# Paced loading of the expert weights in the MoE phase: smaller pieces, one in flight, readiness announced per expert

A Trainium2 kernel in raw Bass, reviewed for correctness before it was run.

## The reference

~~~python
import numpy as np
import jax
import jax.numpy as jnp
def _softmax(x, axis=-1):
    return jax.nn.softmax(x, axis=axis)
def _gelu(x):
    return jax.nn.gelu(x, approximate=True)
def _silu(x):
    return jax.nn.silu(x)
def _sigmoid(x):
    return jax.nn.sigmoid(x)
def _layernorm(x, axis=-1, eps=1e-05):
    m = jnp.mean(x, axis=axis, keepdims=True)
    v = jnp.var(x, axis=axis, keepdims=True)
    return (x - m) / jnp.sqrt(v + eps)
def _scatter_add(tgt, idx, src, axis=0):
    return tgt.at[idx].add(src)
def _segment_sum(src, seg, n):
    return jax.ops.segment_sum(src, seg, n)
kernel_name = 'mk_xattn_ffn_d1_seqx_r4_cb5258'
def setup_inputs(seed: int=0):
    np.random.seed(seed)
    _w = jnp.asarray
    def _rec_inputs():
        import jax
        import jax.numpy as jnp
        _rk = jax.random.key(seed)
        x = 7.22e-05 + 1 * jax.random.normal(jax.random.fold_in(_rk, 1), (64, 128, 256), jnp.float32)
        _lenS = 128 - jax.random.randint(jax.random.fold_in(_rk, 7), (64,), 0, max(1, 128 // 4) + 1, jnp.int32)
        _lenS2 = 128 - jax.random.randint(jax.random.fold_in(_rk, 8), (64,), 0, max(1, 128 // 4) + 1, jnp.int32)
        _ctx_1024P = jax.random.normal(jax.random.fold_in(_rk, 11), (64, 16, 256), jnp.float32)
        _ctx_1024c = jax.random.dirichlet(jax.random.fold_in(_rk, 511), 0.3 * jnp.ones((16,), jnp.float32), (64, 128))
        _ctx_1024t = jnp.einsum('bsk,bkd->bsd', _ctx_1024c, _ctx_1024P)
        _ctx_1024t = _ctx_1024t * jax.lax.rsqrt(jnp.mean(jnp.square(_ctx_1024t)) + 1e-12) * 0.953939
        ctx_1024 = 4.13588e-05 + 0.999923 * (_ctx_1024t + 0.3 * jax.random.normal(jax.random.fold_in(_rk, 611), (64, 128, 256), jnp.float32))
        return (x, ctx_1024)
    x, ctx_1024 = _rec_inputs()
    def _L0_xattn_setup():
        import jax, jax.numpy as jnp
        import numpy as np
        import math
        B, S, D, H = (4, 512, 256, 16)
        DH = D // H
        def _split_heads(x):
            b, s, _ = x.shape
            return x.reshape(b, s, H, DH).transpose(0, 2, 1, 3)
        key = jax.random.key(seed)
        ks = jax.random.split(key, 12)
        sc = 1.0 / math.sqrt(D)
        return {'x_q': jax.random.normal(ks[0], (B, S, D), jnp.float32), 'x_kv': jax.random.normal(ks[1], (B, S, D), jnp.float32), 'W_q': jax.random.normal(ks[2], (D, D), jnp.float32) * sc, 'b_q': jnp.zeros((D,), jnp.float32), 'W_k': jax.random.normal(ks[3], (D, D), jnp.float32) * sc, 'b_k': jnp.zeros((D,), jnp.float32), 'W_v': jax.random.normal(ks[4], (D, D), jnp.float32) * sc, 'b_v': jnp.zeros((D,), jnp.float32), 'W_out': jax.random.normal(ks[5], (D, D), jnp.float32) * sc, 'b_out': jnp.zeros((D,), jnp.float32)}
    _L0_xattn_all = _L0_xattn_setup()
    _L0_xattn_in = {k: v for k, v in _L0_xattn_all.items() if k in ('W_q', 'b_q', 'W_k', 'b_k', 'W_v', 'b_v', 'W_out', 'b_out')}
    del _L0_xattn_all
    def _L0_ffn_setup():
        import jax, jax.numpy as jnp
        import numpy as np
        D = 256
        H = 512
        E = 8
        K = 2
        B, T = (4, 512)
        key = jax.random.key(seed)
        ks = jax.random.split(key, 7)
        s = 0.02
        return {'x': jax.random.normal(ks[0], (B, T, D), dtype=jnp.float32), 'W1': jax.random.normal(ks[1], (E, D, 2 * H), dtype=jnp.float32) * s, 'b1': jnp.zeros((E, 2 * H), dtype=jnp.float32), 'W2': jax.random.normal(ks[2], (E, H, D), dtype=jnp.float32) * s, 'b2': jnp.zeros((E, D), dtype=jnp.float32), 'Wr': jax.random.normal(ks[3], (D, E), dtype=jnp.float32) * s, 'br': jnp.zeros((E,), dtype=jnp.float32)}
    _L0_ffn_all = _L0_ffn_setup()
    _L0_ffn_in = {k: v for k, v in _L0_ffn_all.items() if k in ('W1', 'b1', 'W2', 'b2', 'Wr', 'br')}
    del _L0_ffn_all
    return {'x': x, 'ctx_1024': ctx_1024, 'L0_xattn_W_q': _L0_xattn_in['W_q'], 'L0_xattn_b_q': _L0_xattn_in['b_q'], 'L0_xattn_W_k': _L0_xattn_in['W_k'], 'L0_xattn_b_k': _L0_xattn_in['b_k'], 'L0_xattn_W_v': _L0_xattn_in['W_v'], 'L0_xattn_b_v': _L0_xattn_in['b_v'], 'L0_xattn_W_out': _L0_xattn_in['W_out'], 'L0_xattn_b_out': _L0_xattn_in['b_out'], 'L0_ffn_W1': _L0_ffn_in['W1'], 'L0_ffn_b1': _L0_ffn_in['b1'], 'L0_ffn_W2': _L0_ffn_in['W2'], 'L0_ffn_b2': _L0_ffn_in['b2'], 'L0_ffn_Wr': _L0_ffn_in['Wr'], 'L0_ffn_br': _L0_ffn_in['br']}
def reference(x, ctx_1024, L0_xattn_W_q, L0_xattn_b_q, L0_xattn_W_k, L0_xattn_b_k, L0_xattn_W_v, L0_xattn_b_v, L0_xattn_W_out, L0_xattn_b_out, L0_ffn_W1, L0_ffn_b1, L0_ffn_W2, L0_ffn_b2, L0_ffn_Wr, L0_ffn_br):
    import jax
    import jax.numpy as jnp
    def _L0_xattn_ref(x_q, x_kv, W_q, b_q, W_k, b_k, W_v, b_v, W_out, b_out):
        import jax, jax.numpy as jnp
        import numpy as np
        import math
        B, S, D, H = (4, 512, 256, 16)
        DH = D // H
        def _split_heads(x):
            b, s, _ = x.shape
            return x.reshape(b, s, H, DH).transpose(0, 2, 1, 3)
        q = x_q @ W_q.T + b_q
        k = x_kv @ W_k.T + b_k
        v = x_kv @ W_v.T + b_v
        qh, kh, vh = (_split_heads(q), _split_heads(k), _split_heads(v))
        scale = 1.0 / math.sqrt(DH)
        scores = jnp.einsum('bhqd,bhkd->bhqk', qh, kh) * scale
        attn = jax.nn.softmax(scores, axis=-1)
        ctx = jnp.einsum('bhqk,bhkd->bhqd', attn, vh)
        ctx = ctx.transpose(0, 2, 1, 3).reshape(x_q.shape[0], x_q.shape[1], D)
        return ctx @ W_out.T + b_out
    def _L0_ffn_ref(x, W1, b1, W2, b2, Wr, br):
        import jax, jax.numpy as jnp
        import numpy as np
        D = 256
        H = 512
        E = 8
        K = 2
        B, T = (4, 512)
        Bb, Tt, Dd = x.shape
        xf = x.reshape(-1, Dd)
        logits = xf @ Wr + br
        topk_val, topk_idx = jax.lax.top_k(logits, K)
        scores = jax.nn.softmax(topk_val, axis=-1)
        h = jnp.einsum('nd,edh->enh', xf, W1) + b1[:, None, :]
        a, g = jnp.split(h, 2, axis=-1)
        act = jax.nn.silu(a) * g
        out_e = jnp.einsum('enh,ehd->end', act, W2) + b2[:, None, :]
        out_ne = out_e.transpose(1, 0, 2)
        gathered = jnp.take_along_axis(out_ne, topk_idx[:, :, None], axis=1)
        out = jnp.sum(gathered * scores[:, :, None], axis=1)
        return out.reshape(Bb, Tt, Dd)
    x = x + _L0_xattn_ref(_layernorm(x, axis=-1), ctx_1024, L0_xattn_W_q, L0_xattn_b_q, L0_xattn_W_k, L0_xattn_b_k, L0_xattn_W_v, L0_xattn_b_v, L0_xattn_W_out, L0_xattn_b_out)
    x = x + _L0_ffn_ref(_layernorm(x, axis=-1), L0_ffn_W1, L0_ffn_b1, L0_ffn_W2, L0_ffn_b2, L0_ffn_Wr, L0_ffn_br)
    return x
_drawn_inputs = setup_inputs
def setup_inputs(seed=0):
    import zlib
    import numpy as np
    out = dict(_drawn_inputs(seed))
    spreads = {'L0_xattn_b_q': (0.0, 0.385),
     'L0_xattn_b_k': (0.0, 0.8),
     'L0_xattn_b_v': (0.0, 0.1),
     'L0_xattn_b_out': (0.0, 0.1),
     'L0_ffn_b1': (0.0, 0.8),
     'L0_ffn_b2': (0.0, 0.1),
     'L0_ffn_br': (0.0, 0.1)}
    factors = {'L0_ffn_W1': 3.476, 'L0_ffn_W2': 3.451}
    for name, (base, spread) in spreads.items():
        noise = np.random.default_rng([zlib.crc32(name.encode()), seed]).standard_normal(out[name].shape)
        drawn = base * np.exp(spread * noise) if base else spread * noise
        out[name] = jnp.asarray(drawn.astype(out[name].dtype))
    for name, factor in factors.items():
        out[name] = (out[name] * factor).astype(out[name].dtype)
    return out
~~~

## The kernel before

This version passed the check below.

Parts that the change does not touch are left out, as marked.

~~~python
from contextlib import ExitStack
import concourse.bass as bass
from concourse import mybir
F32 = mybir.dt.float32
F32R = mybir.dt.float32r
BF16 = mybir.dt.bfloat16
I32 = mybir.dt.int32
U32 = mybir.dt.uint32
ALU = mybir.AluOpType
ACT = mybir.ActivationFunctionType
AX_X = mybir.AxisListType.X
P = 128
D = 256
KC = D // P
H = 16
DH = D // H
E = 8
TOPK = 2
F = 512
FC = F // P
EPS = 1e-5
SCALE = DH ** -0.5
GB = 4
LB = 8
HC = 4
NCH = H // HC
TERMS_Q = (0, 0, 1, 1, 0, 2)
TERMS_K = (0, 1, 0, 1, 2, 0)
SCG = 16 * GB * TOPK
NSTK = 2 * len(TERMS_Q)
KS = len(TERMS_Q) * DH
ROW = 272
TOK, GATE = D, D + 1
C_ID, C_TRI, C_ONE, C_I8, C_BASE, C_THR, C_BLK, C_T8, C_P, C_END = 0, 128, 256, 384, 392, 400, 464, 608, 672, 673
def sizes(NB):
    T = NB * P
    REG = T + P
    NBLK = (T * TOPK + E * (P - 1)) // P
    return T, REG, NBLK
def moe_layer(nc, x, ctx_in, wqT, wkT, wvT, woT, bq, bk, bv, bo, w1, b1, w2, b2, wr, br, cst, out):
    NB = x.shape[0]
    T, REG, NBLK = sizes(NB)
    NI = NB // LB
    assert NB % LB == 0 and NI >= 3
    xs = nc.dram_tensor("routed_rows", (E * REG + P, ROW), F32, kind="Internal").ap()
    assert NB // GB == E * KC
    w1p = [nc.dram_tensor(f"w1_{n}_dram", (E * D, 2 * F), F32, kind="Internal").ap() for n in ("hi", "lo")]
    outer = ExitStack()
    with outer:
        def sem(name):
            return outer.enter_context(nc.semaphore(name))
        bank = [outer.enter_context(nc.psum_tensor(f"bank{i}", [P, 512], F32)) for i in range(8)]
        consts = outer.enter_context(nc.sbuf_tensor("consts", [P, C_END], F32))
        cm = outer.enter_context(nc.sbuf_tensor("routed_before", [P, GB + 1, E], BF16))
        ones_bf = outer.enter_context(nc.sbuf_tensor("ones_bf", [P, P], BF16))
# ... lines 56 to 58 left out
        attention(nc, sem, bank, consts, ident, ones_bf, cm, s_const, s_carry, NB, NI, REG, xs,
                  x, ctx_in, wqT, wkT, wvT, woT, bq, bk, bv, bo, wr, br, w1, w1p, cst, out)
        experts(nc, sem, bank, consts, ident, ones_bf, cm, T, REG, NBLK, xs, w1p, b1, w2, b2, out)
def attention(nc, sem, bank, consts, ident, ones_bf, cm, s_const, s_carry, NB, NI, REG, xs,
              x, ctx_in, wqT, wkT, wvT, woT, bq, bk, bv, bo, wr, br, w1, w1p, cst, out):
    parts_dram = nc.dram_tensor("qk_parts_dram", (2, 3, KC, P, GB * P), BF16, kind="Internal").ap()
    def real(i, j):
        return not isinstance(i, int) or 0 <= LB * i + j < NB
    def count(i, j, per=1, done=None):
        return i * (LB * per) + (j * per + (per if done is None else done))
    def groups(i, j, per=1):
        return i * (LB // GB * per) + (j // GB + 1) * per
# ... lines 71 to 74 left out
    with ExitStack() as ctx:
        def sb(name, shape, dt):
            return ctx.enter_context(nc.sbuf_tensor(name, shape, dt))
# ... lines 78 to 169 left out
        def take(eng, name):
            eng.sem_inc(s_took[name], 1)
        def run(eng, slot, before):
            before()
# ... lines 174 to 182 left out
        PROJ = {1: (("qk", 0), ("v", 0), ("qk", 1), ("v", 1)), 2: (("qk", 2), ("qk", 3), ("v", 2), ("v", 3))}
        def ahead(i, j, point, qk, v, xt):
            q, g1 = j % GB, (j // GB + 1) * GB
            if q in PROJ and real(i, g1):
                kind, n = PROJ[q][point]
                if kind == "qk":
                    qk(i, g1, n)
                else:
                    v(i, g1 + n)
            if q == 3 and point % 2 == 0 and real(i, g1 + GB):
# ... lines 193 to 195 left out
        def first_group(qk, v):
            for q in (1, 2):
                for kind, n in PROJ[q]:
                    if kind == "qk":
                        qk(0, 0, n)
                    else:
                        v(0, n)
        @block.sync
        def _(sp):
            def load_in(i, j):
                q = j % GB
                if real(i, j - GB):
                    sp.wait_ge(s_xn, groups(i, j - GB, 2) - (1 if q < 2 else 0))
                sp.dma_start(x_in[:, q, :], x[batch(i, j)]).then_inc(s_ldx[q], 16)
                if real(i, j - GB):
# ... lines 211 to 218 left out
            def load_stack(i, j, w):
# ... lines 220 to 224 left out
                sp.wait_ge(s_prt[w], groups(i, j, 16 * 2 * KC))
                for s, part in enumerate(terms):
                    sp.dma_start(stack[par][DH * s:DH * (s + 1), :, :],
                                 parts_dram[w, part].rearrange("c (h d) n -> d (c h) n", d=DH)).then_inc(s_stk, 16)
            def before():
                sp.dma_start(consts[:], cst).then_inc(s_const, 16)
                for n, w in enumerate((wqT, wkT, wvT, woT)):
                    sp.dma_start(w_in[:, n], w.rearrange("(c p) n -> p c n", p=P)).then_inc(s_w, 16)
                sp.dma_start(wrs[:], wr.rearrange("(c p) e -> p c e", p=P)).then_inc(s_w, 16)
                for n, b in enumerate((bq, bq, bk, bk)):
                    c = n % 2
                    sp.dma_start(bqk[:, n:n + 1], b[c * P:(c + 1) * P].rearrange("(p o) -> p o", o=1)).then_inc(s_w, 16)
                for c in range(KC):
                    sp.dma_start(bvc[:, c:c + 1], bv[c * P:(c + 1) * P].rearrange("(p o) -> p o", o=1)).then_inc(s_w, 16)
                for dst, b in ((bob, bo), (brb, br)):
                    sp.dma_start(dst[:], b.rearrange("(o n) -> o n", o=1).to_broadcast([P, b.shape[0]])).then_inc(s_w, 16)
                for q in range(GB):
                    load_in(0, q)
# ... lines 243 to 248 left out
            def slot(i, j):
# ... lines 250 to 270 left out
                if q == 3 and real(i, j):
                    sp.wait_ge(s_w1l, groups(i, j))
                    for part, src in enumerate((w1ch, w1c)):
                        sp.dma_start(w1p[part][bass.ds(group(i, j) * P, P), :], src).then_inc(s_w1s, 16)
                if q == 1 and real(i, g1):
                    store_parts(i, g1, 0)
# ... lines 277 to 294 left out
        def _(pe):
            mm = nc.tensor.matmul
            def split3(dst, a_hi, a_lo, b_hi, b_lo):
                n = len(a_hi)
                for c in range(n):
                    mm(dst, a_hi[c], b_hi[c], start=(c == 0), stop=False)
                    mm(dst, a_hi[c], b_lo[c], start=False, stop=False)
                    last = mm(dst, a_lo[c], b_hi[c], start=False, stop=(c == n - 1))
                return last
            def to_T(i, j):
                q = j % GB
                if q % 2 == 0:
                    pe.wait_ge(s_xn, groups(i, j, 2) - (1 if q == 0 else 0))
                pe.wait_ge(s_ldc[q], groups(i, j, 16))
                if q == 0:
                    if real(i, j - 1):
                        pe.wait_ge(s_v, count(i, j - 1))
                else:
                    pe.wait_ge(s_xl, count(i, j - 1))
                for c in range(2 * KC):
                    src = (xn if c < KC else c_in)[:, q, (c % KC) * P:(c % KC + 1) * P]
                    last = nc.tensor.transpose(bank[5][:, c * P:(c + 1) * P], src, ident)
                last.then_inc(s_xT, 1)
            def qk_proj(i, j, o):
                if o == 0:
                    pe.wait_ge(s_xl, count(i, j + GB - 1))
                elif o < 3:
                    pe.wait_ge(s_v, count(i, j + o - 1))
                else:
                    pe.wait_ge(s_r, groups(i, j, 4) - 4 + o)
                w, c0, src = (0 if o < 2 else 1), (o % 2) * P, (0 if o < 2 else KC)
                split3(bank[5][:, :],
                       [w_hi[:, w, c, c0:c0 + P] for c in range(KC)], [w_lo[:, w, c, c0:c0 + P] for c in range(KC)],
                       [t_hi[:, src + c, :] for c in range(KC)], [t_lo[:, src + c, :] for c in range(KC)]
                       ).then_inc(s_qk, 1)
            def v_proj(i, j):
                q = j % GB
                if q < 3:
                    pe.wait_ge(s_r, groups(i, j, 4) - (3, 2, 0)[q])
                else:
                    pe.wait_ge(s_v, count(i, j - 1))
                sl = slice(q * P, (q + 1) * P)
# ... lines 337 to 458 left out
        def _(act):
# ... lines 460 to 481 left out
            def ln1_norm(i, j):
                act.wait_ge(s_rs1, groups(i, j, 2) - (1 if j % GB == 0 else 0))
                for h in range(2):
                    if real(i, j + h - GB):
# ... lines 486 to 569 left out
        def _(dve):
            V = nc.vector
            def ln1_stats(i, j):
                n = groups(i, j, 2) - (1 if j % GB == 0 else 0)
                for h in range(2):
                    dve.wait_ge(s_ldx[j % GB + h], groups(i, j, 16))
# ... lines 576 to 695 left out
            def before():
                dve.sem_inc(s_free, LB)
                V.memset(va[:].rearrange("p b h d -> p (b h d)"), 0.0).then_inc(s_zero, 1)
                dve.wait_ge(s_zero, 1)
# ... lines 700 to 751 left out
                    V.bn_aggr(mv2[:, jj % 2, :], st2[:]).then_inc(s_mv2, 1)
                if real(i, j - 2):
                    dve.wait_ge(s_rs, count(i, j - 2))
                    if real(i, j - 3):
                        dve.wait_ge(s_t2, count(i, j - 3))
                    V.tensor_tensor(cn[:].rearrange("p (h d) -> p h d", h=H), psv[:, :, 0:DH],
                                    rs[:].rearrange("p (h o) -> p h o", o=1).to_broadcast([P, H, DH]), ALU.mult).then_inc(s_cn, 1)
                if real(i, jj):
                    dve.wait_ge(s_mv2, count(i, jj))
                    if real(i, jj - 1):
                        dve.wait_ge(s_rs2, count(i, jj - 1))
                    V.tensor_scalar(ve2[:], mv2[:, jj % 2, 1:2], EPS, None, ALU.add).then_inc(s_ve2, 1)
                routing(i, j, "cn")
                if real(i, j):
                    maxima(i, j, 2)
                ahead(i, j, 0, remainder, none, xT_lo)
                routing(i, j, 0)
                if real(i, j):
                    maxima(i, j, 3)
                routing(i, j, "max3")
                if real(i, j):
                    dve.wait_ge(s_mx, count(i, j, NCH))
                    if real(i, j - 1):
                        dve.wait_ge(s_mt, count(i, j - 1))
                    V.tensor_scalar(nm[:, 0, :], mx[:, j % 2, :], -1.0, None, ALU.mult).then_inc(s_nmh, 1)
                    dve.wait_ge(s_nmh, count(i, j))
                    V.scalar_tensor_tensor(nm[:, 1, :], mx[:, j % 2, :], -1.0, nm[:, 0, :], ALU.mult,
                                           ALU.subtract).then_inc(s_nm, 1)
                if real(i, j - 2):
                    dve.wait_ge(s_ch, count(i, j - 2))
                    for c in range(KC):
                        last = V.scalar_tensor_tensor(cl[:, c, :], bank[7][:, c * P:(c + 1) * P], bvc[:, c:c + 1],
                                                      ch[:, c, :].bitcast(F32), ALU.add, ALU.subtract)
                    last.then_inc(s_cl, 1)
                ahead(i, j, 1, remainder, none, xT_lo)
                routing(i, j, 1)
                if q == 2 and real(i, j):
                    dve.wait_ge(s_w1h, groups(i, j))
                    V.tensor_tensor(w1c.bitcast(F32R), w1c, w1ch, ALU.subtract).then_inc(s_w1l, 1)
                ahead(i, j, 2, remainder, none, xT_lo)
                if real(i, j - 3):
                    dve.wait_ge(s_lg, count(i, j - 3))
                    V.tensor_tensor(lg[:, (j - 3) % LB, :], bank[6][:, 0:E], brb[:], ALU.add).then_inc(s_lgt, 1)
                routing(i, j, 2)
                if q in (1, 2) and real(i, g1 + GB):
                    ln1_stats(i, g1 + GB + 2 * (q - 1))
                ahead(i, j, 3, remainder, none, xT_lo)
                routing(i, j, 3)
            run(dve, slot, before)
        @block.gpsimd
        def _(pool):
            G = nc.gpsimd
            def part2(i, j, o):
                pool.wait_ge(s_p1, groups(i, j, 4) - 3 + o)
                G.tensor_tensor(parts[:, o, 2, :], rem[:, o, :], parts[:, o, 1, :], ALU.subtract).then_inc(s_p2, 1)
            def rstd(s_ve, s_pr, s_done, n, ve, mean, half, minus, rstd, shift):
                pool.wait_ge(s_ve, n)
                G.tensor_tensor(minus, zero[:, 0:half], mean, ALU.subtract).then_inc(s_pr, 1)
                G.tensor_tensor(rstd, ve, mhalf[:, 0:half], ALU.pow).then_inc(s_pr, 1)
                pool.wait_ge(s_pr, 2 * n)
                G.tensor_tensor(shift, minus, rstd, ALU.mult).then_inc(s_done, 1)
            def rstd1(i, j):
                n = groups(i, j, 2) - (1 if j % GB == 0 else 0)
                if real(i, j - 2):
                    pool.wait_ge(s_xn, n - 1)
                rstd(s_ve1, s_pr1, s_rs1, n, ve1[:], mv1[:, :, 0], 2, nm1[:], rs1[:], nb1[:])
            def free_rows(i, j):
                pool.wait_ge(s_sc, count(i, j, 16 * TOPK))
                pool.sem_inc(s_free, 1)
            def scatter(i, j):
                for k in range(TOPK):
                    G.indirect_dma_start(out=xs[:, :],
                                         out_offset=bass.IndirectOffsetOnAxis(
                                             ap=dsti[:, (j // GB) % 2, j % GB, k:k + 1], axis=0),
                                         in_=xr[:, j % LB, :], in_offset=None).then_inc(s_sc, 16)
            def before():
                pool.wait_ge(s_set, 1)
                pool.wait_ge(s_w, 16 * 13)
                for h in range(4):
                    rstd1(0, 2 * h)
                for o in range(4):
                    part2(0, 0, o)
            def slot(i, j):
                q, g1 = j % GB, (j // GB + 1) * GB
                if q >= 2 and real(i, g1 + GB):
                    rstd1(i, g1 + GB + 2 * (q - 2))
                if real(i, j - 2):
                    jj = j - 2
                    pool.wait_ge(s_ldr[jj % 2], i * (LB // 2 * 16) + (jj // 2 + 1) * 16)
                    if real(i, jj - 2):
                        pool.wait_ge(s_x2, count(i, jj - 2))
                    G.tensor_tensor(xrb[:, jj % 2, :], xres[:, jj % 2, :], bob[:], ALU.add).then_inc(s_xb, 1)
                if real(i, j - 3):
                    jj, k = j - 3, (j - 3) % 2
                    if real(i, jj - 2):
                        pool.wait_ge(s_n2, count(i, jj - 2))
                    rstd(s_ve2, s_pr2, s_rs2, count(i, jj), ve2[:], mv2[:, k, 0:1], 1, nm2[:, k:k + 1],
                         rs2[:, k:k + 1], nb2[:, k:k + 1])
                if j > 0 and real(i, j - 9):
                    free_rows(i, j - 9)
                if q == 1 and real(i, g1):
                    part2(i, g1, 0)
                if q == 2 and real(i, g1):
                    part2(i, g1, 2)
                    part2(i, g1, 3)
                if real(i, j - 8):
                    pool.wait_ge(s_route, groups(i, j - 8))
                    take(pool, "pool")
                    scatter(i, j - 8)
                    if j == LB - 1:
                        free_rows(i, j - 8)
                if q == 1 and real(i, g1):
                    part2(i, g1, 1)
                if isinstance(i, int) and i == NI and j == GB:
                    for b in range(1, GB):
                        scatter(i, j - 8 + b)
            run(pool, slot, before)
            pool.wait_ge(s_sc, 16 * TOPK * NB)
def experts(nc, sem, bank, consts, ident, ones_bf, cm, T, REG, NBLK, xs, w1p, b1, w2, b2, out):
    U = 4
    NT = (NBLK + U - 1) // U * U
    NTH = T // P
    NB1 = E * 2 * F
    with ExitStack() as ctx:
        def sb(name, shape, dt):
            return ctx.enter_context(nc.sbuf_tensor(name, shape, dt))
        w1h = sb("w1_hi", [P, E * KC * 2 * F], F32R)
        w1l = sb("w1_lo", [P, E * KC * 2 * F], F32R)
        w2s = sb("w2_sb", [P, E * FC * D], F32)
        bp = sb("bias_parts", [P, NB1 + E * D], BF16)
        scratch = sb("table_scratch", [P, (E + 2) * NT], F32)
        bsp = sb("bias_split", [P, NB1 // P + E * D // P], F32)
        bpt = sb("bias_part_tiles", [P, 3, NB1 // P + E * D // P], BF16)
        sel3 = sb("three_ones", [P, P], BF16)
        cnt = sb("counts", [P, E], F32)
        nbk = sb("blocks_of", [P, E], F32)
        incl = sb("blocks_upto", [P, E], F32)
        flat = scratch[0:1, :]
        ej, st = (flat[:, (E + k) * NT:(E + k + 1) * NT] for k in range(2))
        tab = sb("tables", [1, 2, NT], I32)
        prow = sb("idle_at", [1, E], I32)
        prf = sb("idle_at_f", [1, E], F32)
        xb = sb("block_rows", [P, 2, ROW], F32)
        tk = sb("block_tokens", [P, U], I32)
        gt = sb("block_gates", [P, U], F32)
        pad = xb[:, 1, :]
        xh = sb("block_T_hi", [P, 2, KC * P], F32R)
        xl = sb("block_T_lo", [P, 2, KC * P], F32R)
        sa = sb("silu_a", [P, F], F32)
        ac = sb("act", [P, F], F32)
        aT = sb("act_T", [P, FC, P], F32)
        yg = sb("y_gated", [P, 2, D], F32)
        s_cnt = sem("counts_summed"); s_t = sem("table_step"); s_tab = sem("tables_done")
        s_bl = sem("biases_loaded"); s_bs = sem("bias_step"); s_bd = sem("bias_parts_placed"); s_bz = sem("bias_zeroed")
        s_we = [sem(f"expert{e}_loaded") for e in range(E)]; s_ready = sem("experts_ready")
        s_pad = sem("idle_rows_ready"); s_pd = sem("idle_rows_stored")
        s_ld = [sem(f"block_loaded{k}") for k in range(2)]
        s_meta = sem("block_meta_read"); s_xT = sem("block_T_done"); s_xh = sem("block_hi_done"); s_xl = sem("block_lo_done")
        s_a = sem("w1a_done"); s_g = sem("w1g_done"); s_sa = sem("silu_done"); s_ac = sem("act_done")
        s_at = sem("act_T_done"); s_aT = sem("act_T_copied"); s_y = sem("w2_done"); s_yg = sem("y_gated_done")
        s_add = sem("rows_added"); s_turn = sem("add_turns")
        block = ctx.enter_context(nc.Block())
        def turns(eng, first, slot, last):
            first()
            for u in range(U):
                slot(0, u)
            with eng.Fori(1, NT // U - 1) as i:
                for u in range(U):
                    slot(i, u)
            for u in range(U):
                slot(NT // U - 1, u)
            last(NT // U)
        def blk(i, u):
            return i * U + u
        def real(i, u):
            return not isinstance(i, int) or 0 <= i * U + u < NT
        def n(i, u):
            return i * U + (u + 1)
        def n2(i, u):
            return i * (U // 2 * 16) + (u // 2 + 1) * 16
        @block.sync
        def _(sp):
            sp.dma_start(bsp[:, 0:NB1 // P], b1.rearrange("e n -> (e n)").rearrange("(p n) -> p n", p=P)).then_inc(s_bl, 16)
            sp.dma_start(bsp[:, NB1 // P:], b2.rearrange("e n -> (e n)").rearrange("(p n) -> p n", p=P)).then_inc(s_bl, 16)
            for e in range(E):
                for dst, src in ((w1h, w1p[0]), (w1l, w1p[1])):
                    sp.dma_start(dst[:, e * KC * 2 * F:(e + 1) * KC * 2 * F].bitcast(F32).rearrange("p (c n) -> p c n", c=KC),
                                 src[e * D:(e + 1) * D, :].rearrange("(c p) n -> p c n", p=P)).then_inc(s_we[e], 16)
                sp.dma_start(w2s[:, e * FC * D:(e + 1) * FC * D].rearrange("p (c n) -> p c n", c=FC),
                             w2[e].rearrange("(c p) n -> p c n", p=P)).then_inc(s_we[e], 16)
                if e == 0:
                    sp.wait_ge(s_bs, 5)
                    sp.wait_ge(s_bz, 1)
                    for k in range(3):
                        sp.dma_start(bp[k:k + 1, 0:NB1].rearrange("o (p n) -> o p n", p=P),
                                     bpt[:, k, 0:NB1 // P]).then_inc(s_bd, 16)
                        sp.dma_start(bp[k:k + 1, NB1:].rearrange("o (p n) -> o p n", p=P),
                                     bpt[:, k, NB1 // P:]).then_inc(s_bd, 16)
            for e in range(E):
                sp.wait_ge(s_we[e], 48)
                sp.sem_inc(s_ready, 1)
        @block.tensor
        def _(pe):
            mm = nc.tensor.matmul
            mm(bank[0][:, 0:E], ones_bf[:], cm[:, GB, :], start=True, stop=True).then_inc(s_cnt, 1)
            pe.wait_ge(s_bd, 16 * 6)
            def to_T(i, u):
                pe.wait_ge(s_ld[u % 2], n2(i, u))
                if real(i, u - 1):
                    pe.wait_ge(s_xl, n(i, u - 1))
                for c in range(KC):
                    last = nc.tensor.transpose(bank[4][:, c * P:(c + 1) * P], xb[:, u % 2, c * P:(c + 1) * P], ident)
                last.then_inc(s_xT, 1)
            def up(i, u, e, half):
                bk = bank[2 * (u % 2) + half]
                for c in range(KC):
                    h, l = (t[:, u % 2, c * P:(c + 1) * P] for t in (xh, xl))
                    at = e * (KC * 2 * F) + (c * 2 * F + half * F)
                    mm(bk[:, :], h, w1h[:, bass.ds(at, F)], start=(c == 0), stop=False)
                    mm(bk[:, :], h, w1l[:, bass.ds(at, F)], start=False, stop=False)
                    mm(bk[:, :], l, w1h[:, bass.ds(at, F)], start=False, stop=False)
                return mm(bk[:, :], sel3[:], bp[:, bass.ds(e * (2 * F) + half * F, F)], start=False, stop=True)
            def act_T(i, u):
                pe.wait_ge(s_ac, n(i, u))
                if real(i, u - 1):
                    pe.wait_ge(s_aT, n(i, u - 1))
                for c in range(FC):
                    last = nc.tensor.transpose(bank[5][:, c * P:(c + 1) * P], ac[:, c * P:(c + 1) * P], ident)
                last.then_inc(s_at, 1)
            def down(i, u, e):
                pe.wait_ge(s_aT, n(i, u))
                if real(i, u - 2):
                    pe.wait_ge(s_yg, n(i, u - 2))
                bk = bank[6 + u % 2]
                for c in range(FC):
                    mm(bk[:, 0:D], aT[:, c, :], w2s[:, bass.ds(e * (FC * D) + c * D, D)], start=(c == 0), stop=False)
                mm(bk[:, 0:D], sel3[:], bp[:, bass.ds(e * D + NB1, D)], start=False, stop=True).then_inc(s_y, 1)
            def expert(i, u):
                return pe.value_load(tab[0:1, 0, bass.ds(blk(i, u), 1)], min_val=0, max_val=E - 1)
            def slot(i, u):
                if real(i, u - 1):
                    act_T(i, u - 1)
                if real(i, u + 1):
                    to_T(i, u + 1)
                pe.wait_ge(s_xl, n(i, u))
                e = expert(i, u)
                pe.wait_ge(s_ready, e + 1)
                if real(i, u - 2):
                    pe.wait_ge(s_sa, n(i, u - 2))
                up(i, u, e, 0).then_inc(s_a, 1)
                if real(i, u - 2):
                    pe.wait_ge(s_ac, n(i, u - 2))
                up(i, u, e, 1).then_inc(s_g, 1)
                if real(i, u - 1):
                    down(i, u - 1, expert(i, u - 1))
            def last(i):
                act_T(i, -1)
                down(i, -1, expert(i, -1))
            turns(pe, lambda: to_T(0, 0), slot, last)
        @block.scalar
        def _(act):
            def load(i, u):
                r = act.value_load(tab[0:1, 1, bass.ds(blk(i, u), 1)], min_val=0, max_val=E * REG)
                if real(i, u - 2):
                    act.wait_ge(s_xT, n(i, u - 2))
                    act.wait_ge(s_meta, n(i, u - 2))
                act.dma_start(xb[:, u % 2, :], xs[bass.ds(r, P), :]).then_inc(s_ld[u % 2], 16)
            def first():
                act.wait_ge(s_pad, 1)
                for e in range(E):
                    r = act.value_load(prow[0:1, e:e + 1], min_val=0, max_val=E * REG - P)
                    act.dma_start(xs[bass.ds(r, P), :], pad).then_inc(s_pd, 16)
                act.dma_start(xs[E * REG:E * REG + P, :], pad).then_inc(s_pd, 16)
                act.dma_start(out[T:T + P, :], pad[:, 0:D]).then_inc(s_pd, 16)
                act.wait_ge(s_pd, 16 * (E + 2))
                load(0, 0)
                load(0, 1)
                x_hi(0, 0)
            def x_hi(i, u):
                act.wait_ge(s_xT, n(i, u))
                if real(i, u - 2):
                    act.wait_ge(s_g, n(i, u - 2))
                nc.scalar.activation(xh[:, u % 2, :], bank[4][:, 0:D], ACT.Copy).then_inc(s_xh, 1)
            def slot(i, u):
                if real(i, u + 2):
                    load(i, u + 2)
                if real(i, u - 1):
                    act.wait_ge(s_at, n(i, u - 1))
                    if real(i, u - 2):
                        act.wait_ge(s_y, n(i, u - 2))
                    nc.scalar.activation(aT[:].rearrange("p c n -> p (c n)"), bank[5][:, :], ACT.Copy).then_inc(s_aT, 1)
                if real(i, u + 1):
                    x_hi(i, u + 1)
                act.wait_ge(s_a, n(i, u))
                if real(i, u - 1):
                    act.wait_ge(s_ac, n(i, u - 1))
                nc.scalar.activation(sa[:], bank[2 * (u % 2)][:, :], ACT.Silu).then_inc(s_sa, 1)
            def last(i):
                act.wait_ge(s_at, n(i, -1))
                act.wait_ge(s_y, n(i, -2))
                nc.scalar.activation(aT[:].rearrange("p c n -> p (c n)"), bank[5][:, :], ACT.Copy).then_inc(s_aT, 1)
            turns(act, first, slot, last)
        @block.vector
        def _(dve):
            V = nc.vector
            V.memset(sel3[:], 0.0).then_inc(s_t, 1)
            V.memset(pad, 0.0).then_inc(s_t, 1)
            dve.wait_ge(s_t, 2)
            V.memset(sel3[0:3, :], 1.0)
            steps = [2]
            def step(ins):
                steps[0] += 1
                ins.then_inc(s_t, 1)
                dve.wait_ge(s_t, steps[0])
            V.tensor_scalar(pad[:, TOK:TOK + 1].bitcast(I32), consts[:, C_P:C_P + 1], float(T), None, ALU.add)
            dve.wait_ge(s_cnt, 1)
            step(V.tensor_copy(cnt[:], bank[0][:, 0:E]))
            scr = scratch[:, 0:E * NTH].rearrange("p (e k) -> p e k", e=E)
            step(V.tensor_tensor(scr, cnt[:].rearrange("p (e o) -> p e o", o=1).to_broadcast([P, E, NTH]),
                                 consts[:, C_THR:C_THR + NTH].rearrange("p (o k) -> p o k", o=1).to_broadcast([P, E, NTH]),
                                 ALU.is_gt))
            step(V.tensor_reduce(nbk[:], scr, AX_X, ALU.add))
            scr = scratch[:, 0:E * E].rearrange("p (e k) -> p e k", e=E)
            step(V.tensor_tensor(scr, consts[:, C_T8:C_T8 + E * E].rearrange("p (e k) -> p e k", e=E),
                                 nbk[:].rearrange("p (o k) -> p o k", o=1).to_broadcast([P, E, E]), ALU.mult))
            step(V.tensor_reduce(incl[:], scr, AX_X, ALU.add))
            scr = flat[:, 0:NT * E].rearrange("p (b e) -> p b e", e=E)
            step(V.tensor_tensor(scr, consts[0:1, C_BLK:C_BLK + NT].rearrange("p (b o) -> p b o", o=1).to_broadcast([1, NT, E]),
                                 incl[0:1, :].rearrange("p (o e) -> p o e", o=1).to_broadcast([1, NT, E]), ALU.is_ge))
            step(V.tensor_reduce(ej, scr, AX_X, ALU.add))
            step(V.tensor_tensor(scr, scr, nbk[0:1, :].rearrange("p (o e) -> p o e", o=1).to_broadcast([1, NT, E]), ALU.mult))
            step(V.tensor_reduce(st, scr, AX_X, ALU.add))
            step(V.tensor_tensor(st, consts[0:1, C_BLK:C_BLK + NT], st, ALU.subtract))
            step(V.tensor_scalar(st, st, float(P), None, ALU.mult))
            step(V.scalar_tensor_tensor(st, ej, float(REG), st, ALU.mult, ALU.add))
            step(V.tensor_scalar(tab[:, 1, :], st, float(E * REG), None, ALU.min))
            step(V.tensor_scalar(tab[:, 0, :], ej, float(E - 1), None, ALU.min))
            step(V.tensor_tensor(prf[:], cnt[0:1, :], consts[0:1, C_BASE:C_BASE + E], ALU.add))
            V.tensor_copy(prow[:], prf[:]).then_inc(s_tab, 1)
            dve.wait_ge(s_tab, 1)
            dve.sem_inc(s_pad, 1)
            dve.wait_ge(s_bl, 32)
            bsteps = [0]
            def bstep(ins):
                bsteps[0] += 1
                ins.then_inc(s_bs, 1)
                dve.wait_ge(s_bs, bsteps[0])
            bstep(V.tensor_copy(bpt[:, 0, :], bsp[:]))
            bstep(V.tensor_tensor(bsp[:], bsp[:], bpt[:, 0, :], ALU.subtract))
            bstep(V.tensor_copy(bpt[:, 1, :], bsp[:]))
            bstep(V.tensor_tensor(bsp[:], bsp[:], bpt[:, 1, :], ALU.subtract))
            bstep(V.tensor_copy(bpt[:, 2, :], bsp[:]))
            def x_lo(i, u):
                dve.wait_ge(s_xh, n(i, u))
                V.tensor_tensor(xl[:, u % 2, :], bank[4][:, 0:D], xh[:, u % 2, :].bitcast(F32), ALU.subtract).then_inc(s_xl, 1)
                if real(i, u - U):
                    dve.wait_ge(s_add, i * (U * 16) + (u - U + 1) * 16)
                V.tensor_copy(tk[:, u % U:u % U + 1], xb[:, u % 2, TOK:TOK + 1].bitcast(I32))
                e = dve.value_load(tab[0:1, 0, bass.ds(blk(i, u), 1)], min_val=0, max_val=E - 1)
                V.tensor_copy(gt[:, u % U:u % U + 1], xb[:, u % 2, bass.ds(e + GATE, 1)]).then_inc(s_meta, 1)
            def gate(i, u):
                dve.wait_ge(s_y, n(i, u))
                dve.wait_ge(s_meta, n(i, u))
                if real(i, u - 2):
                    dve.wait_ge(s_add, i * (U * 16) + (u - 2 + 1) * 16)
                V.tensor_scalar(yg[:, u % 2, :], bank[6 + u % 2][:, 0:D], gt[:, u % U:u % U + 1], None, ALU.mult).then_inc(s_yg, 1)
            def slot(i, u):
                if real(i, u + 1):
                    x_lo(i, u + 1)
                dve.wait_ge(s_g, n(i, u))
                dve.wait_ge(s_sa, n(i, u))
                if real(i, u - 1):
                    dve.wait_ge(s_at, n(i, u - 1))
                V.tensor_tensor(ac[:], bank[2 * (u % 2) + 1][:, :], sa[:], ALU.mult).then_inc(s_ac, 1)
                if real(i, u - 1):
                    gate(i, u - 1)
            turns(dve, lambda: x_lo(0, 0), slot, lambda i: gate(i, -1))
        @block.gpsimd
        def _(pool):
            nc.gpsimd.memset(bp[:].bitcast(U32), 0).then_inc(s_bz, 1)
            def slot(i, u):
                pool.wait_ge(s_yg, n(i, u))
                if real(i, u - 1):
                    pool.wait_ge(s_add, i * (U * 16) + u * 16)
                pool.sem_inc(s_turn, 1)
                nc.gpsimd.indirect_dma_start(out=out[:, :],
                                             out_offset=bass.IndirectOffsetOnAxis(ap=tk[:, u:u + 1], axis=0),
# ... lines 1139 to 1141 left out
_INS = ["x", "ctx_1024", "L0_xattn_W_q", "L0_xattn_W_k", "L0_xattn_W_v", "L0_xattn_W_out", "L0_xattn_b_q", "L0_xattn_b_k",
        "L0_xattn_b_v", "L0_xattn_b_out", "L0_ffn_W1", "L0_ffn_b1", "L0_ffn_W2", "L0_ffn_b2", "L0_ffn_Wr", "L0_ffn_br"]
_TRANSPOSED = ("L0_xattn_W_q", "L0_xattn_W_k", "L0_xattn_W_v", "L0_xattn_W_out")
def shape_constants(NB):
    import numpy as np
    T, REG, NBLK = sizes(NB)
# ... lines 1148 to 1160 left out
def kernel(**inputs):
# ... lines 1162 to 1166 left out
    NB = inputs["x"].shape[0]
    laid = {n: _np.ascontiguousarray(_np.asarray(inputs[n]).T if n in _TRANSPOSED else inputs[n]) for n in _INS}
    laid["constants"] = shape_constants(NB)
    for name, a in laid.items():
        arrays[f"in_{name}"] = a
        args.append(nc.dram_tensor(f"in_{name}", a.shape, mybir.dt.from_np(a.dtype), kind="ExternalInput").ap())
    args.append(nc.dram_tensor("out_rows", (NB * P + P, D), F32, kind="ExternalOutput").ap())
# ... lines 1174 to 1177 left out
~~~

## The change

The expert phase used to queue the 21 weight loads of experts 1 to 7 all at once, so they shared the DMA engines with the first block loads. The new version cuts each expert's weights into five pieces, sends expert 0 immediately, and holds the rest until the first two blocks of rows have arrived. After that it keeps one weight piece in flight at a time. Each expert is announced on `s_ready` once it is complete, all but the last while the first piece of the next expert is already moving.

~~~diff
--- before.py
+++ after.py
@@ -933,24 +933,32 @@
         def _(sp):
             sp.dma_start(bsp[:, 0:NB1 // P], b1.rearrange("e n -> (e n)").rearrange("(p n) -> p n", p=P)).then_inc(s_bl, 16)
             sp.dma_start(bsp[:, NB1 // P:], b2.rearrange("e n -> (e n)").rearrange("(p n) -> p n", p=P)).then_inc(s_bl, 16)
             for e in range(E):
-                for dst, src in ((w1h, w1p[0]), (w1l, w1p[1])):
-                    sp.dma_start(dst[:, e * KC * 2 * F:(e + 1) * KC * 2 * F].bitcast(F32).rearrange("p (c n) -> p c n", c=KC),
-                                 src[e * D:(e + 1) * D, :].rearrange("(c p) n -> p c n", p=P)).then_inc(s_we[e], 16)
-                sp.dma_start(w2s[:, e * FC * D:(e + 1) * FC * D].rearrange("p (c n) -> p c n", c=FC),
-                             w2[e].rearrange("(c p) n -> p c n", p=P)).then_inc(s_we[e], 16)
+                pieces = []
+                for c in range(KC):
+                    at = (e * KC + c) * 2 * F
+                    for dst, src in ((w1h, w1p[0]), (w1l, w1p[1])):
+                        pieces.append((dst[:, at:at + 2 * F].bitcast(F32), src[e * D + c * P:e * D + (c + 1) * P, :]))
+                pieces.append((w2s[:, e * FC * D:(e + 1) * FC * D].rearrange("p (c n) -> p c n", c=FC),
+                               w2[e].rearrange("(c p) n -> p c n", p=P)))
+                for k, (dst, src) in enumerate(pieces):
+                    if e > 0:
+                        sp.wait_ge(s_we[e if k else e - 1], 16 * (k if k else len(pieces)))
+                    sp.dma_start(dst, src).then_inc(s_we[e], 16)
+                    if e > 0 and k == 0:
+                        sp.sem_inc(s_ready, 1)
                 if e == 0:
                     sp.wait_ge(s_bs, 5)
                     sp.wait_ge(s_bz, 1)
                     for k in range(3):
                         sp.dma_start(bp[k:k + 1, 0:NB1].rearrange("o (p n) -> o p n", p=P),
                                      bpt[:, k, 0:NB1 // P]).then_inc(s_bd, 16)
                         sp.dma_start(bp[k:k + 1, NB1:].rearrange("o (p n) -> o p n", p=P),
                                      bpt[:, k, NB1 // P:]).then_inc(s_bd, 16)
-            for e in range(E):
-                sp.wait_ge(s_we[e], 48)
-                sp.sem_inc(s_ready, 1)
+                    sp.wait_ge(s_ld[1], 16)
+            sp.wait_ge(s_we[E - 1], 16 * len(pieces))
+            sp.sem_inc(s_ready, 1)
         @block.tensor
         def _(pe):
             mm = nc.tensor.matmul
             mm(bank[0][:, 0:E], ones_bf[:], cm[:, GB, :], start=True, stop=True).then_inc(s_cnt, 1)
~~~

## The check

The check is the build for the chip, then a run in the instruction-level simulator with its race detector on. The run must end, and the outputs must be finite and agree with the reference within bounds. The ways it can end:

A. it passes
B. a data race: two accesses to the same memory (SBUF, PSUM or DRAM) that nothing orders, a PSUM bank conflict among them
C. a semaphore race: a wait that different increments can meet, or an increment or clear that is not ordered with a wait and can change what the wait sees
D. deadlock or hang: instructions wait on each other for ever, whether the build finds the cycle, the simulator stops, or the run times out
E. NaN or inf turns up in an output or on the way
F. wrong values: finite, but they differ from the reference by more than the check allows
G. a read of memory that was never written or still holds another tile's data, or an access out of bounds
H. the build refuses the kernel: no space, an operand or instruction that the hardware rules do not allow, or a check of the builder such as low-precision accumulation
I. the chip stops the program with an error

## The review, before the run

The change is confined to the sync engine's program in `experts`. The questions are whether the pieces cover the same bytes, whether the counts match, whether the new wait on `s_ld[1]` can close a cycle, and whether `s_ready` still means what the tensor engine assumes.

**Coverage and layout.** The old load put row `e*D + c*P + p` at column `e*KC*2*F + c*2*F + n`. The new one uses `at = (e * KC + c) * 2 * F` with rows `e * D + c * P` to `e * D + (c + 1) * P`, which is the same map. Both sides are [128, 1024] F32 after the bitcast. Over e and c the 16 slices tile all 16384 columns of `w1h` and of `w1l`. `w2s` is loaded as before. No column is left unwritten, and no cast is asked of a sync-queue DMA.

**Counts on `s_we`.** `pieces` has 2*KC + 1 = 5 entries, so each semaphore ends at 80.
- For e = 0, five DMAs are in flight on one semaphore. The only wait is for the full 80, so partial increments from several DMAs cannot satisfy it early.
- For e > 0 and k > 0, the wait is `s_we[e] >= 16*k` before piece k is issued. Exactly k DMAs have incremented by then, each completed before the next was issued.
- For e > 0 and k = 0, the wait is `s_we[e-1] >= 80`, again the whole total.
- The last wait is `s_we[7] >= 80`, so no weight DMA is outstanding at the end.

**Meaning of `s_ready`.** The increment at expert e, k = 0 follows the wait for expert e-1 in sync program order. Value m therefore means experts 0 to m-1 have landed. Seven increments in the loop and one after it give 8. The tensor engine waits on `s_ready, e + 1` with e at most 7. The piece issued just before the increment belongs to expert e, which that increment does not announce. `down(i, u - 1, ...)` uses an expert already waited for in the previous slot.

**The new wait `sp.wait_ge(s_ld[1], 16)`.** This line deserves the least trust.
- Cycle check: `load(0, 1)` sits in the scalar engine's `first`, after `s_pad` and `s_pd`, with no wait on `s_xT` or `s_meta` because u - 2 is negative. `s_pad` comes from the vector table steps, which need only `s_cnt` from the first matmul. None of these needs `s_ready` or a weight.
- The tensor engine blocks on `s_bd >= 96`. Those six bias DMAs are issued before the new wait, and they need only `s_bs` and `s_bz`, with `s_bl` and the vector table steps behind `s_bs`. No cycle exists.
- Ambiguity check: the next increment of `s_ld[1]` is `load(0, 3)`. It waits for `s_xT >= 2`, and that transpose itself waits for `s_ld[1] >= 16`. The first 16 counts can only be those of `load(0, 1)`.
- A count of 32 or more would still pass a `wait_ge`. The earlier passing kernel already has lagging waits. In `x_lo(0, 4)` the vector engine waits for `s_add >= 16` while DMA 1 may already be raising it.

**Data ordering.** PE reads of `w1h`, `w1l` and `w2s` follow `s_ready`, which follows the completion waits. The bias path and its waits are untouched. `w1p` is written in the attention phase, and this change does not alter the hand-over. No PSUM bank or SBUF allocation changes.

**Python details.** `k` is reused by the bias loop only after the piece loop has ended. `pieces` survives the outer loop with length 5.

**Numerics and time.** The bytes and the arithmetic are identical. Thirty-five serial 512 KiB DMAs take some hundreds of microseconds at most and only delay the later experts.

Chances: A 91%, B 2%, C 3%, D 2%, E 0.3%, F 0.5%, G 0.4%, H 0.6%, I 0.2%.

Forecast: A

## The result

The version passed the check.

## Which parts matter

Each of these was run through the same check:

- the change without its part at lines 950 to 952 (from `for e in range(E):`) of the kernel before: failed with a data race ("RaceCondition: Single-core race (core 0) / READ(w2_sb) without proper synchronization with prior op WRITE(w2_sb) that updates expert7_loaded to 80, but this READ only waited on expert7_loaded >= 64. The prior op is SDMA packets on HWDGE queue of SP (qSPDynamicHW) engines 0,1,2,3,4,5,6,7,8,9,10,11,12,13,14,15 (#813 on engine 0). / Prior Instruction I-7095 :  SP DMACopy wait:S[expert7_loaded]>=64 out=[dt.float32@w2_sb_set+7168:[[8192, 128], [256, 4], [1, 256]]] in=[dt.float32@in_L0_ffn_W2_set+917504:[[256, 128], [32768, 4], [1, 256]]] queue=qSPDynamicHW mo")

## Why

The new sync program loads the same bytes and changes how they are cut, when they are sent and how they are announced. Four places carry the risk.

**What a value of `s_ready` means.** The tensor engine reads weights only behind `pe.wait_ge(s_ready, e + 1)`. For expert e > 0 the sync engine first runs `sp.wait_ge(s_we[e if k else e - 1], 16 * (k if k else len(pieces)))` with k = 0, which is `s_we[e - 1] >= 80`. It then starts the new piece and runs `sp.sem_inc(s_ready, 1)`. Value m therefore says that experts 0 to m - 1 have landed. The loop gives seven increments, for e = 1 to 7.

**The last expert.** No later trip waits for expert 7's fifth piece, so the closing pair does it: `sp.wait_ge(s_we[E - 1], 16 * len(pieces))`, which is 80, and then the eighth increment.

The run without this part decides how much hangs on it. There the old loop stays, with `sp.wait_ge(s_we[e], 48)`. After the piece loop `s_ready` is 7. The old loop's first trip waits for `s_we[0] >= 48`, which 80 already meets, so it raises `s_ready` to 8 with expert 7's last piece possibly in flight. The strongest wait sync has made on `s_we[7]` by then is 64, the one before piece k = 4.

The tool names exactly this: "updates expert7_loaded to 80, but this READ only waited on expert7_loaded >= 64". The named write starts at `w2_sb_set+7168`, which is 7 * FC * D = 7 * 4 * 256, expert 7's `w2s` piece. That variant also raises `s_ready` to 15 in all, and the e = 7 trip's wait for 48 is weaker than the 64 already passed.

**Partial counts.** Expert 0 has five loads on one semaphore, and its only wait is for all 80. For later experts each piece waits for the full total of the earlier ones, so one weight load is in flight. The Trainium skill, page "DMA: Bandwidth & Descriptors", says that with two loads in flight on one semaphore an intermediate total can be reached before the first load has landed. A wait of `16 * (k - 1)` would put two or more in flight and bring that ambiguity into the intermediate waits (not run).

**The wait `sp.wait_ge(s_ld[1], 16)`.** Its producer is `load(0, 1)` in the scalar engine's `first`. That needs `s_pad`, `s_pd` and the tables, and none of these needs `s_ready`. The bias stores that release `s_bd` come earlier in sync order. The passing run confirms that no cycle closes.

A bound of 32 would close one (not run). Its producer, `load(0, 3)`, sits in the scalar engine's slot (0, 1), behind slot (0, 0)'s wait for `s_a`. The tensor engine raises `s_a` only after its wait on `s_ready`. Sync would not yet have made its first increment.

**Coverage.** `at = (e * KC + c) * 2 * F` and rows `e * D + c * P` reproduce the old map, and the output check passed.

The evidence does not settle whether the `s_ld[1]` wait is needed for correctness. The one partial run dropped it together with the final wait, and the reported race concerns the final wait. From the code it orders no weight read. Whether the pacing saves time is not shown either.

## On a chip

No chip run is shown. The ordering of the weight loads rests on waits for the full count of every load issued so far on the semaphore; the Trainium skill, page "DMA: Bandwidth & Descriptors", says that only the full count means that all data have landed. How long 35 loads taken one at a time hold up the later experts on silicon is left open, and nothing shown measures it.

## The review in hindsight

The forecast of A was right. The deciding step was "Value m therefore means experts 0 to m-1 have landed", together with the closing wait, "`s_we[7] >= 80`, so no weight DMA is outstanding at the end". The partial run bears on that pair: with the old loop left in place, its first trip, behind a wait on `s_we[0]`, raises `s_ready` to 8 while expert 7's `w2s` piece is covered only up to 64.

The review gave its least trust to `s_ld[1]` and closed the cycle question there correctly, naming the producer and its prerequisites. It spent one line on the final wait. It did not say that the old announcement loop could not stay, since its first trip would make the eighth increment behind a wait on `s_we[0]` alone, which is the slip the run demonstrates. The old total of 48 is also too small for five loads, but no run isolates that: with 80 in its place the first trip would pass just the same. That is a matter of emphasis; the count of 80 it gave is correct.

## What to carry to other kernels

When a load is split into more pieces, recompute every wait on its semaphore, and when its announcement moves, look for an old one left in place: in the partial run the old loop's first trip raised `s_ready` to 8, and the race detector reported a read covered only to 64 of 80. When readiness of one item is announced on the next item's trip, check that the last item has its own full wait and increment after the loop. Where several loads share one semaphore, check for each wait below the final total that no later load can start before the loads it counts have landed.
